# A change to a kernel

A Trainium2 kernel in raw Bass for eight cores. Each change is traced through the code before it is run; then its result is given, and at the end why.

## The inputs

From the reference program:

~~~python
kernel_name = 'mk_seq_postln_d1_jaxref_1024_9dcb24'
def setup_inputs(seed: int = 0):
    np.random.seed(seed)
    _w = jnp.asarray
    def _L0_attn_setup():
        import jax, jax.numpy as jnp
        import numpy as np
        B, S, D = (4, 2048, 1024)
        key = jax.random.key(seed)
        k1, k2 = jax.random.split(key)
        x = jax.random.normal(k1, (B, S, D), dtype=jnp.float32)
        W = jax.random.normal(k2, (2 * D, D), dtype=jnp.float32) * 0.02
        return {'x': x, 'W': W}
    _L0_attn_in = _L0_attn_setup()
    def _L0_ffn_setup():
        import jax, jax.numpy as jnp
        import numpy as np
        DIM = 1024
        def _reference_tuple_inner(x, W_r, W_k, W_v, mu_r, mu_k):
            B, T, C = x.shape
            x_prev = jnp.concatenate([jnp.zeros((B, 1, C), x.dtype), x[:, :-1, :]], axis=1)
            xr = mu_r * x + (1.0 - mu_r) * x_prev
            xk = mu_k * x + (1.0 - mu_k) * x_prev
            r = jax.nn.sigmoid(jnp.einsum('btc,dc->btd', xr, W_r))
            k = jnp.einsum('btc,dc->btd', xk, W_k)
            k_act = jnp.square(jax.nn.relu(k))
            out = r * jnp.einsum('btc,dc->btd', k_act, W_v)
            new_state = x[:, -1, :]
            return (out, new_state)
        key = jax.random.key(seed)
        ks = jax.random.split(key, 6)
        B, T, C = (8, 2048, DIM)
        x = jax.random.normal(ks[0], (B, T, C), dtype=jnp.float32)
        s = 1.0 / np.sqrt(C)
        W_r = jax.random.uniform(ks[1], (C, C), jnp.float32, -s, s)
        W_k = jax.random.uniform(ks[2], (C, C), jnp.float32, -s, s)
        W_v = jax.random.uniform(ks[3], (C, C), jnp.float32, -s, s)
        mu_r = jax.random.uniform(ks[4], (C,), jnp.float32)
        mu_k = jax.random.uniform(ks[5], (C,), jnp.float32)
        return {'x': x, 'W_r': W_r, 'W_k': W_k, 'W_v': W_v, 'mu_r': mu_r, 'mu_k': mu_k}
    _L0_ffn_in = _L0_ffn_setup()
    _d = {
        "L0_attn_x": _L0_attn_in["x"],
        "L0_attn_W": _L0_attn_in["W"],
        "L0_ffn_W_r": _L0_ffn_in["W_r"],
        "L0_ffn_W_k": _L0_ffn_in["W_k"],
        "L0_ffn_W_v": _L0_ffn_in["W_v"],
        "L0_ffn_mu_r": _L0_ffn_in["mu_r"],
        "L0_ffn_mu_k": _L0_ffn_in["mu_k"],
    }
    _x0 = _d["L0_attn_x"]
    _d["L0_attn_x"] = jax.random.normal(jax.random.fold_in(jax.random.key(seed), 1), (8, 2048, 1024), dtype=_x0.dtype)
    del _x0
    return _d
~~~

## The kernel

This version passes the check below. Parts that the changes do not touch are left out, as marked.

~~~python
import contextlib
import itertools
import numpy as np
import concourse.bass as bass
import concourse.mybir as mybir
from concourse.bass_utils import run_bass_kernel_spmd
F32 = mybir.dt.float32
BF16 = mybir.dt.bfloat16
AF = mybir.ActivationFunctionType
ALU = mybir.AluOpType
AX = mybir.AxisListType
S, D = 2048, 1024
NCH = D // 128
NQ = S // 128
EPS = 1e-5
BASE = 16_416
KB = 1024
# ... lines 18 to 24 stand in the diff
    nc = bass.Bass("TRN2", target_bir_lowering=False)
    def din(name, shape):
        return nc.dram_tensor(name, shape, F32, kind="ExternalInput").ap()
    x0_d = din("x0", [D, S])
# ... lines 29 to 39 left out
    def at(name, shape, dt, off):
        return nc.alloc_sbuf_tensor_at(name, shape, dt, offset=BASE + off, align_bytes=4).ap()
    def hilo(name, n, w, off):
        hi = at(name + "H", [128, n * w], BF16, off).rearrange("p (c w) -> p c w", w=w)
        lo = at(name + "L", [128, n * w], BF16, off + 2 * n * w).rearrange("p (c w) -> p c w", w=w)
        return hi, lo
    oA, oB, oC, oD, oE, oF, oG = 0, 32 * KB, 64 * KB, 96 * KB, 128 * KB, 160 * KB, 176 * KB
    oST = 192 * KB
    oX = oST + NST * STG_B
    oM = oX + 4 * KB
    K = [hilo("K0", 8, 512, oA), hilo("K1", 8, 512, oB), hilo("K2", 8, 512, oC), hilo("K3", 8, 512, oE)]
    V = [hilo("V0", 4, 1024, oA + 16 * KB), hilo("V1", 4, 1024, oB + 16 * KB),
# ... lines 52 to 63 stand in the diff
    def seven(name, w, off):
        return at(name, [128, 7 * w], BF16, off).rearrange("p (m w) -> p m w", w=w)
    UO = {o: (seven(f"UO{o}H", 512, o), seven(f"UO{o}L", 512, o + 7 * KB))
          for o in (oC, oC + 14 * KB, oG, oF)}
    def unit_out(u):
        return UO[oC + u % 2 * 14 * KB if u < 5 else oF if u == 7 else oG]
# ... lines 70 to 84 stand in the diff
          for i, o in enumerate([oA + 16 * KB, oA + 20 * KB, oB + 24 * KB, oB + 28 * KB, oD + 8 * KB, oD + 12 * KB])]
    IDN = at("IDN", [128, 128], F32, oM)
# ... lines 87 to 95 stand in the diff
    MV = [at(f"MV{i}", [128, 2], F32, oM + 1200 + 8 * i) for i in range(2)]
    VE = [at(f"VE{i}", [128, 1], F32, oM + 1216 + 4 * i) for i in range(2)]
    RS = [at(f"RS{i}", [128, 1], F32, oM + 1224 + 4 * i) for i in range(2)]
    NEGH = at("NEGH", [128, 1], F32, oM + 1232)
    CONST0 = nc.alloc_sbuf_tensor_at("CONST0", [128, 1], F32, offset=BASE + oM + 1236, align_bytes=4)
    nc.const_aps.register(F32, 0.0, CONST0.ap())
    NM = [at(f"NM{i}", [128, 1], F32, oM + 1240 + 4 * i) for i in range(2)]
    NB = [at(f"NB{i}", [128, 1], F32, oM + 1248 + 4 * i) for i in range(2)]
    SM = [at(f"SM{i}", [128, 1], F32, oM + 1256 + 4 * i) for i in range(2)]
    SQ = [at(f"SQ{i}", [128, 1], F32, oM + 1264 + 4 * i) for i in range(2)]
    MUR1 = at("MUR1", [128, NCH], F32, oM + 1272)
    MUK1 = at("MUK1", [128, NCH], F32, oM + 1304)
    ZERO = at("ZERO", [128, 512], F32, oX)
    PS = [nc.alloc_psum_tensor(f"ps{i}", [128, 512], F32).ap() for i in range(8)]
    stack = contextlib.ExitStack()
    def sem(name):
        return stack.enter_context(nc.semaphore(name))
    ld_c = sem("ld_c")
    ld_st = [sem(f"ld_st{i}") for i in range(NST)]
    ld_z, st_x1, st_xt = ([sem(f"{n}{i}") for i in range(2)] for n in ("ld_z", "st_x1", "st_xt"))
    st_zero, st_w = sem("st_zero"), sem("st_w")
# ... lines 117 to 123 stand in the diff
    pe_m = {m: sem(f"pe_m{m}") for m in range(1, 8)}
    v_step, v_st, v_p, v_pt = sem("v_step"), sem("v_st"), sem("v_p"), sem("v_pt")
    v_negm, v_z, v_var, v_x1 = sem("v_negm"), sem("v_z"), sem("v_var"), sem("v_x1")
    v_ut, v_w, v_mx, v_ac = sem("v_ut"), sem("v_w"), sem("v_mx"), sem("v_ac")
    v_c = {k: sem(f"v_c{k}") for k in (11, 22, 21, 12)}
    v_u = {k: sem(f"v_u{k}") for k in (2, 3, 4)}
    v_last = sem("v_last")
    v_rm, v_y, v_init = sem("v_rm"), sem("v_y"), sem("v_init")
    a_st, a_p, a_pt, a_exp, a_xt = sem("a_st"), sem("a_p"), sem("a_pt"), sem("a_exp"), sem("a_xt")
    a_w, a_mx, a_ac, a_u1, a_y = sem("a_w"), sem("a_mx"), sem("a_ac"), sem("a_u1"), sem("a_y")
    a_re, a_ka, a_sig = sem("a_re"), sem("a_ka"), sem("a_sig")
    a_sm, a_nm, a_sq = sem("a_sm"), sem("a_nm"), sem("a_sq")
    g_rs, g_nb, g_s, g_add = sem("g_rs"), sem("g_nb"), sem("g_s"), sem("g_add")
    g_step, g_zero = sem("g_step"), sem("g_zero")
    def xs(tt, cc, x):
        return "st", x0_d[cc * 128:(cc + 1) * 128, tt * 512:(tt + 1) * 512], x[0][:, cc, :], x[1][:, cc, :]
    def ws(d, h, cc, w):
        c = slice(h * 512, (h + 1) * 512)
        return "st", d[cc * 128:(cc + 1) * 128, c], w[0][:, cc, c], w[1][:, cc, c]
    CH = []
    N = {}
    def add(name, items):
        N[name] = (len(CH), len(CH) + len(items))
# ... lines 147 to 150 left out
    def mixed(x):
        tt, p = 3 - x % 16 // 4, x % 4
        add(f"m{x}", [("m", x1t_d[c * 128:(c + 1) * 128, tt * 512 + 127:tt * 512 + 640], 2 * x + e)
                      for e, c in enumerate((p + 4, p))])
    add("first", [y for cc in range(NCH) for y in (xs(0, cc, XP[0]), ws(wk_d, 0, cc, WK), ws(wk_d, 1, cc, WK))])
    add("wv", [ws(wv_d, h, cc, WV) for h in range(2) for cc in range(NCH)])
    add("x1", [xs(1, cc, XP[1]) for cc in range(NCH)])
    unit(0)
    unit(1)
    add("x2", [xs(2, cc, XP[2]) for cc in range(NCH)])
    for u in range(2, 7):
        unit(u)
    add("x3", [xs(3, cc, XP[3]) for cc in range(NCH)])
    unit(7)
    add("xq0", [xs(0, cc, XQ[0]) for cc in range(NCH)])
    add("xq2", [xs(2, cc, XQ[2]) for cc in range(NCH)])
    unit(8)
    unit(9)
    add("xq1a", [xs(1, cc, XQ[1]) for cc in range(4)])
    unit(10)
    add("xq1b", [xs(1, cc, XQ[1]) for cc in range(4, 8)])
# ... lines 172 to 175 left out
    for n in range(len(CH)):
        i = n % NST if n < N["m0"][0] else (n - N["m0"][0]) % 4
        PLACE.append(i)
        OLD.append(last.get(i))
        NTH.append(1 if OLD[n] is None else NTH[OLD[n]] + 1)
        last[i] = n
    def landed(wait, n):
        wait(ld_st[PLACE[n]], 16 * NTH[n])
    n_plain = list(itertools.accumulate(1 if c[0] == "st" else 0 for c in CH))
    def plain(n):
# ... lines 186 to 193 stand in the diff
        tt, j = ss // 4, ss % 4
        return ("V" if (j >= 2) != (tt == 3) else "K"), j % 2, tt
    def G(q):
        return q // 4 + 1
    def first(q):
        return sum(G(p) for p in ORDER[:POS[q]])
    def wid(q, g):
        return min(512, (q + 1) * 128 - g * 512)
    def before(q):
# ... lines 203 to 214 stand in the diff
        return (3 - n % 8 // 2) * 512
    PROD = {1: (2, 0), 2: (0, 1), 3: (6, 2), 4: (1, 6), 5: (3, 3), 6: (4, 4), 7: (5, 5)}
    ORDER_P = (1, 2, 6, 7, 5, 4, 3)
    QUARTERS = [(i, j, u) for u in range(2) for i, j in ((0, 0), (1, 1), (1, 0), (0, 1))]
    BANKS = (0, 1, 2, 3, 6, 7)
    BANKS8 = (4, 5, 2, 3, 6, 7, 0, 1)
    def bank(n, k):
        t = 7 * n + ORDER_P.index(k)
        return PS[BANKS[t % 6] if t < 14 else BANKS8[(t - 14) % 8]]
    def kept(wait, n):
        for i in range(3):
            wait(st_o[i], 16 * ((n - i + 2) // 3))
    def product_read(wait, n, k):
        if k == 1:
            wait(a_u1, n + 1)
        elif k in (6, 7, 5):
            wait(v_u[{6: 2, 7: 3, 5: 4}[k]], n + 1)
        else:
            wait(v_c[{2: 11, 4: 21, 3: 12}[k]], n + 1)
# ... lines 234 to 239 left out
    def pair_free(wait, x):
        if x >= 6:
            wait(v_ac, 2 * (x - 1))
        elif x >= 4:
            wait(pe_s, 40)
        elif x > 0:
            wait(v_ac, 2 * x)
        else:
            wait(v_pt, first(8) + 3)
    def sync_program(sy):
# ... lines 250 to 255 left out
        def load(n):
            if OLD[n] is not None:
# ... lines 258 to 260 left out
                elif old[0] == "m":
                    sy.wait_ge(v_mx, old[2] + 1)
                elif old[2] < 11 and OLD[n] == N[f"u{old[2]}"][0]:
# ... lines 264 to 272 left out
        def load_unit(x):
            if x < 32:
                for n in range(*N[f"m{x}"]):
                    load(n)
                return
            pair_free(sy.wait_ge, x)
            b, p = x // 4 - 8, x % 4
            t0 = (3 - b) * 512
            for e, c in enumerate((p + 4, p)):
                sy.dma_start(out=tp(x)[:, e * 512:(e + 1) * 512],
                             in_=ka_d[c * 128:(c + 1) * 128, t0:t0 + 512]).then_inc(ld_t[x % 2], 16)
# ... lines 284 to 307 left out
        def store_rows(g):
# ... lines 309 to 313 left out
            for h in range(2):
                c = slice(h * 512, (h + 1) * 512)
# ... lines 316 to 319 left out
        sy.dma_start(out=IDN, in_=ident_d).then_inc(ld_c, 16)
        sy.dma_start(out=MASK, in_=mask_d).then_inc(ld_c, 16)
        sy.dma_start(out=MUR, in_=mur_d).then_inc(ld_c, 16)
        sy.dma_start(out=MUK, in_=muk_d).then_inc(ld_c, 16)
        for n in range(12, N["xq2"][0] + 5):
            load(n)
# ... lines 326 to 351 stand in the diff
            elif q == 11:
                loads(N["u10"][0], N["xq1b"][0] + 1)
            elif q == 10:
                loads(*N["u11"])
            elif q == 9:
                sy.wait_ge(pe_s, first(8) + 3)
# ... lines 358 to 360 left out
                for i in range(2):
                    sy.wait_ge(st_xt[i], 16 * (POS[11] + 1))
                sy.wait_ge(st_zero, 32)
                load_unit(0)
                load_unit(1)
                load_slot(0, 5, ld_w[0])
            elif q == 8:
                sy.wait_ge(st_w, 32 * 12)
                load_slot(0, 6, ld_wg)
                load_unit(2)
                load_slot(0, 2, ld_wg)
            elif q == 7:
                load_unit(3)
            elif q == 5:
                for i in range(2):
                    sy.wait_ge(st_xt[i], 16 * (POS[7] + 1))
                load_unit(4)
        for x in (5, 6, 7):
            load_unit(x)
        for b in range(12):
            s = b // 4
            for u in range(2):
                y, t = 4 * b + 4 + 2 * u, 2 * (b - 8) + u
                def refill(y):
                    x = y + 4 if y + 4 < 32 else y + 2
                    if 32 <= x < 48 or y + 4 < 32:
                        if x == 8:
                            for i in range(2):
                                sy.wait_ge(st_xt[i], 16 * 16)
                        if x == 32:
                            kept(sy.wait_ge, 32)
                        load_unit(x)
                def store(k):
                    store_out(8 * b + k)
                    if k in (0, 2, 3, 5, 6) and b % 4 < 3:
                        i = 5 * (b % 4) + (0, 2, 3, 5, 6).index(k)
                        if i == 0 and b == 0:
                            sy.wait_ge(pe_pv, 40)
                            sy.wait_ge(pe_s, 40)
                        elif i == 0:
                            sy.wait_ge(pe_m[3], 8)
                        elif i == 10 and b == 2:
# ... lines 403 to 435 left out
    def gpsimd_program(gp):
        done = [0]
        def step(ins):
            ins.then_inc(g_step, 1)
            done[0] += 1
            gp.wait_ge(g_step, done[0])
        def load_z(q):
            gp.dma_start(out=Z[POS[q] % 2], in_=xtok_d[q * 128:(q + 1) * 128, :]).then_inc(ld_z[POS[q] % 2], 16)
# ... lines 444 to 455 left out
        def sums(x):
# ... lines 457 to 465 left out
            elif x == 5:
                gp.wait_ge(v_pt, 40)
# ... lines 468 to 494 left out
        for m, q in enumerate(ORDER):
# ... lines 496 to 500 left out
            gp.wait_ge(v_x1, m + 1)
            gp.dma_start(out=x1_d[q * 128:(q + 1) * 128, :], in_=Z[m % 2]).then_inc(st_x1[m % 2], 16)
            for i in range(2):
                gp.wait_ge(a_xt, 2 * m + i + 1)
                dst = x1t_d[i * 512:(i + 1) * 512, (q + 1) * 128:(q + 2) * 128].rearrange("(c p) s -> p c s", p=128)
                gp.dma_start(out=dst, in_=XTS[i].rearrange("p (c s) -> p c s", s=128)).then_inc(st_xt[i], 16)
# ... lines 507 to 529 left out
    def tensor_program(te):
        def triple(out, a, b, at_first, at_last):
            te.matmul(out, a[0], b[0], start=at_first, stop=False)
            te.matmul(out, a[0], b[1], start=False, stop=False)
            return te.matmul(out, a[1], b[0], start=False, stop=at_last)
        def staged(n):
            te.wait_ge(v_st, plain(n))
        for cc in range(NCH):
            staged(3 * cc + 1)
            for j in range(8):
                if j == 4:
                    staged(3 * cc + 2)
                c = slice(j * 128, (j + 1) * 128)
                mm = triple(PS[j], (WK[0][:, cc, c], WK[1][:, cc, c]),
                            (XP[0][0][:, cc, :], XP[0][1][:, cc, :]), cc == 0, cc == NCH - 1)
                if cc == NCH - 1:
                    mm.then_inc(pe_p, 1)
        for ss in range(2, 16):
            kind, h, tt = proj(ss)
            for cc in range(NCH):
                if ss < 4:
                    staged(N["wv"][0] + 8 * (ss - 2) + cc)
                elif ss % 4 == 0:
                    staged(N[f"x{tt}"][0] + cc)
                for j in range(4):
                    if cc == 0:
                        te.wait_ge(v_p, 4 * (ss - 2) + j + 1)
                    x = XP[tt]
                    if kind == "K":
                        c = slice((4 * h + j) * 128, (4 * h + j + 1) * 128)
                        a = (WK[0][:, cc, c], WK[1][:, cc, c])
                        b = (x[0][:, cc, :], x[1][:, cc, :])
                    else:
                        a = tuple(y[:, cc, j * 128:(j + 1) * 128] for y in x)
                        b = tuple(y[:, cc, h * 512:(h + 1) * 512] for y in WV)
# ... lines 565 to 606 stand in the diff
            m, w = PROD[k]
            turn = 7 * n + ORDER_P.index(k)
            ps = bank(n, k)
            if 0 in parts:
                if k == 1 and n in (0, 8, 16):
                    te.wait_ge(ld_w[s], 32 * (5 if s == 0 else 7))
                elif k == 6 and u == 0:
                    te.wait_ge(v_ac, 8 * b + 8)
                elif k == 4 and n == 0:
                    te.wait_ge(ld_wg, 32 * 2)
                if turn < 4:
                    te.wait_ge(a_exp, 40)
                elif turn < 6:
                    te.wait_ge(v_z, 16)
                elif turn in (14, 15):
                    te.wait_ge(a_xt, 32)
                else:
                    old = turn - (6 if turn < 14 else 8)
                    product_read(te.wait_ge, old // 7, ORDER_P[old % 7])
            ac = AC[b % 2]
            for t in range(2 if s == 0 else 1):
                for p in parts:
                    if k in (1, 2) and u == 0 and t == 0:
                        te.wait_ge(v_ac, 8 * b + 2 * p + 1)
                    if s == 0:
                        c = slice((2 * u + t) * 128, (2 * u + t + 1) * 128)
                        mm = triple(ps[:, t * 256:(t + 1) * 256], (W[s][w][:, 0, p, c], W[s][w][:, 1, p, c]),
                                    (ac[p][0][:, m, :], ac[p][1][:, m, :]), t + p == 0, t + p == 4)
                    else:
                        c = slice(u * 128, (u + 1) * 128)
                        mm = triple(ps, (ac[p][0][:, m, c], ac[p][1][:, m, c]),
                                    (W[s][w][:, 0, p, :], W[s][w][:, 1, p, :]), p == 0, p == 3)
# ... lines 639 to 660 stand in the diff
                    ph, pl = pt[:, j * 128:(j + 1) * 128], pt[:, w + j * 128:w + (j + 1) * 128]
                    vh, vl = V[g][0], V[g][1]
                    beg, end = g == 0 and j == 0, g == n - 1 and j == nj - 1
                    te.matmul(PS[6], ph, vh[:, j, 0:512], start=beg, stop=False)
                    te.matmul(PS[7], ph, vh[:, j, 512:1024], start=beg, stop=False)
                    te.matmul(PS[6], ph, vl[:, j, 0:512], start=False, stop=False)
                    te.matmul(PS[7], ph, vl[:, j, 512:1024], start=False, stop=False)
                    te.matmul(PS[6], pl, vh[:, j, 0:512], start=False, stop=end)
# ... lines 669 to 678 stand in the diff
                for k in ORDER_P:
                    product(2 * b + u, k, (3,) if b == u == 0 and k in (1, 2) else (0, 1, 2, 3))
                    if b == 0 and u == 0 and k == 3:
                        flip_x(LAST, 0)
                        flip_x(LAST, 1)
    def vector_program(ve):
        done = [0]
        def step(ins):
            ins.then_inc(v_step, 1)
            done[0] += 1
            ve.wait_ge(v_step, done[0])
        def minus(out, high, full):
            return ve.scalar_tensor_tensor(out, high, -1.0, full, op0=ALU.mult, op1=ALU.add)
        def low_st(a, b):
            for n in range(a, b):
                _, _, hi, lo = CH[n]
                ve.wait_ge(a_st, plain(n))
                minus(lo, hi, STG[PLACE[n]][:, 0:512]).then_inc(v_st, 1)
        def low_p(ss):
            kind, h, tt = proj(ss)
            for j in range(4):
                ve.wait_ge(a_p, 4 * ss + j + 1)
                ps = PS[(ss % 2) * 4 + j]
                if kind == "K":
                    minus(K[tt][1][:, 4 * h + j, :], K[tt][0][:, 4 * h + j, :], ps).then_inc(v_p, 1)
                else:
                    c = slice(h * 512, (h + 1) * 512)
                    minus(V[tt][1][:, j, c], V[tt][0][:, j, c], ps).then_inc(v_p, 1)
        def flat(t, a, b):
            return t[:, a:b, :].rearrange("p m w -> p (m w)")
        def unit_parts(u):
            n = N[f"u{u}"][0]
            return tuple(STG[PLACE[n + k]][:, 0:512] for k in range(4)) + unit_out(u)
        def weight_1(u):
            n = N[f"u{u}"][0]
# ... lines 714 to 720 left out
            step(ve.tensor_tensor(UT[:, 0:512], b12, b11, op=ALU.subtract))
            ve.tensor_tensor(UT[:, 512:1024], b22, UT[:, 0:512], op=ALU.subtract).then_inc(v_ut, 1)
            for m, f in enumerate((b11, b21, b22)):
                ve.wait_ge(a_w, 5 * u + m + 1)
                minus(ol[:, m, :], oh[:, m, :], f)
            ve.wait_ge(v_ut, 2 * u + 1)
            ve.wait_ge(a_w, 5 * u + 4)
            step(minus(flat(ol, 3, 5), flat(oh, 3, 5), UT))
        def weight_2(u):
# ... lines 730 to 734 left out
            minus(flat(ol, 5, 7), flat(oh, 5, 7), UT).then_inc(v_w, 1)
        def weight_unit(u):
            weight_1(u)
            weight_2(u)
        ve.memset(NEGH, -0.5)
        ve.memset(CONST0.ap(), 0.0).then_inc(v_init, 1)
        low_st(0, 34)
        low_p(0)
        low_p(1)
        low_st(34, 40)
        low_p(2)
        low_st(40, 48)
# ... lines 747 to 750 left out
        low_st(*N["x2"])
# ... lines 752 to 762 left out
        low_st(*N["x3"])
# ... lines 764 to 767 left out
        low_st(*half("xq0", 0, 4))
        low_p(14)
        low_st(*half("xq0", 4, 8))
        low_p(15)
        def row_max(q, g):
# ... lines 773 to 790 stand in the diff
            for h in range(2):
                st = ve.bn_stats(BN[:, 6 * h:6 * h + 6], src[:, h * 512:(h + 1) * 512])
            step(st)
            step(ve.bn_aggr(MV[m % 2], BN))
            ve.tensor_scalar_add(VE[m % 2], MV[m % 2][:, 1:2], eps).then_inc(v_var, 1)
        def normal(m, buf):
            ve.wait_ge(g_rs, m + 1)
            return ve.tensor_scalar(buf, buf, MV[m % 2][:, 0:1], RS[m % 2],
                                    op0=ALU.subtract, op1=ALU.mult)
        def attn_rows(q):
            m = POS[q]
            ve.wait_ge(ld_z[m % 2], 16 * (m // 2 + 1))
            ve.wait_ge(pe_pv, first(q) + G(q))
            z = Z[m % 2]
            ve.scalar_tensor_tensor(z[:, 0:512], PS[6], RZ[m % 2], z[:, 0:512],
                                    op0=ALU.mult, op1=ALU.add)
            ve.scalar_tensor_tensor(z[:, 512:1024], PS[7], RZ[m % 2], z[:, 512:1024],
                                    op0=ALU.mult, op1=ALU.add).then_inc(v_z, 1)
        def attn_stats(q):
            ve.wait_ge(v_z, POS[q] + 1)
            variance(POS[q], Z[POS[q] % 2], EPS / 4)
        def mix(x):
            mu1 = MUK1 if x < 16 else MUR1
            for e, n in enumerate(range(*N[f"m{x}"])):
# ... lines 815 to 819 left out
        def low_unit(x):
            hi, lo = AC[x // 4 % 2][x % 4]
            ve.wait_ge(a_ac, 2 * x + 1)
            minus(flat(lo, 0, 3), flat(hi, 0, 3), tp(x)[:, 0:768]).then_inc(v_ac, 1)
            ve.wait_ge(a_ac, 2 * x + 2)
            minus(flat(lo, 3, 7), flat(hi, 3, 7), su(x)).then_inc(v_ac, 1)
# ... lines 826 to 861 stand in the diff
                weight_unit(8)
            if q in MIXES:
                mix(MIXES[q])
# ... lines 865 to 867 left out
        def u2(n):
# ... lines 869 to 872 left out
            add_up(SN[1], SN[0], bank(n, 6), v_u[2])
        def u3(n):
# ... lines 875 to 878 left out
            add_up(SN[2], SN[1], bank(n, 7), v_u[3])
        def u4(n):
            ve.wait_ge(v_u[3], n + 1)
            add_up(SN[1], SN[1], bank(n, 5), v_u[4])
        def quarter(b, k):
# ... lines 884 to 886 left out
            if o == 1:
                ve.wait_ge(pe_pv, 40)
            elif 3 <= o < 67:
                ve.wait_ge(st_o[o % 3], 16 * (o // 3))
            elif o >= 67:
# ... lines 892 to 897 left out
            add_up(OUT[o % 3], SN[{11: 0, 22: 2, 21: 2, 12: 1}[c]], bank(n, {11: 2, 22: 5, 21: 4, 12: 3}[c]), v_c[c])
# ... lines 899 to 904 left out
        def early(g, j, sums):
            ve.wait_ge(ld_x1[g % NROW], 16 * (g // NROW + 1))
            c = slice(j * 512, (j + 1) * 512)
            rr, x1 = RR[g % NROW][:, c], X1[g % NROW][:, c]
            step(ve.tensor_tensor(OUT[1 + j], rr, sums, op=ALU.mult))
            step(ve.tensor_tensor(x1, x1, OUT[1 + j], op=ALU.add))
        def late(g, j, ps):
            c = slice(j * 512, (j + 1) * 512)
# ... lines 913 to 915 left out
        for b in range(12):
            for u in range(2):
                n, k, y = 2 * b + u, 4 * u, 4 * b + 4 + 2 * u
                if n == 0:
# ... lines 920 to 923 left out
                    normal(15, Z[1]).then_inc(v_x1, 1)
# ... lines 925 to 964 left out
    def scalar_program(sc):
        def high_st(a, b):
            for n in range(a, b):
                landed(sc.wait_ge, n)
                sc.copy(CH[n][2], STG[PLACE[n]][:, 0:512]).then_inc(a_st, 1)
        def high_p(ss):
            kind, h, tt = proj(ss)
            for j in range(4):
                sc.wait_ge(pe_p, 4 * ss + j + 1)
                ps = PS[(ss % 2) * 4 + j]
                if kind == "K":
                    sc.copy(K[tt][0][:, 4 * h + j, :], ps).then_inc(a_p, 1)
                else:
                    sc.copy(V[tt][0][:, j, h * 512:(h + 1) * 512], ps).then_inc(a_p, 1)
        def flat(t, a, b):
            return t[:, a:b, :].rearrange("p m w -> p (m w)")
        def weight_unit(u):
            n = N[f"u{u}"][0]
            oh = unit_out(u)[0]
            if u == 8:
                sc.wait_ge(pe_s, first(12) + 4)
            elif u > 8 or u == 6:
                sc.wait_ge(st_w, 32 * u)
            elif 2 <= u < 5:
                sc.wait_ge(st_w, 32 * (u - 1))
            for m, k in enumerate((0, 2, 3)):
                landed(sc.wait_ge, n + k)
                sc.copy(oh[:, m, :], STG[PLACE[n + k]][:, 0:512]).then_inc(a_w, 1)
            for h in range(2):
                sc.wait_ge(v_ut, 2 * u + h + 1)
                sc.copy(flat(oh, 3 + 2 * h, 5 + 2 * h), UT).then_inc(a_w, 1)
        sc.wait_ge(v_init, 1)
        sc.copy(SM[0], NEGH)
        high_st(0, 34)
        high_p(0)
        high_p(1)
        high_st(34, 40)
        high_p(2)
        high_st(40, 48)
# ... lines 1004 to 1007 left out
        high_st(*N["x2"])
# ... lines 1009 to 1021 left out
        high_st(*N["x3"])
# ... lines 1023 to 1027 left out
        high_st(*half("xq0", 0, 4))
        high_p(14)
        high_st(*half("xq0", 4, 8))
        high_p(15)
        def expo(q, g):
# ... lines 1033 to 1061 stand in the diff
            for e, n in enumerate(range(*N[f"m{x}"])):
                cc = x % 4 + 4 * (1 - e)
                landed(sc.wait_ge, n)
                sc.activation(out=tp(x)[:, e * 512:(e + 1) * 512], in_=STG[PLACE[n]][:, 1:513],
                              func=AF.Identity, scale=mu[:, cc:cc + 1]).then_inc(a_mx, 1)
        def high_pieces(x):
            b, p = x // 4, x % 4
            if x == 0:
                turned(sc.wait_ge, first(7) - 1)
                turned(sc.wait_ge, first(7) - 2)
            elif x == 1:
                sc.wait_ge(pe_pv, first(8) + 3)
            elif x == 4:
                sc.wait_ge(pe_s, 40)
            elif x == 7:
                sc.wait_ge(pe_pv, 40)
            elif b >= 2 and p == 0:
# ... lines 1079 to 1083 left out
            sc.copy(flat(AC[b % 2][p][0], 0, 3), tp(x)[:, 0:768]).then_inc(a_ac, 1)
        def high_sums(x):
            sc.wait_ge(g_s, x + 1)
            sc.copy(flat(AC[x // 4 % 2][x % 4][0], 3, 7), su(x)).then_inc(a_ac, 1)
        def high_unit(x):
# ... lines 1089 to 1124 stand in the diff
                weight_unit(8)
            if q in MIXES:
                high_pieces(MIXES[q])
        scale(4)
        scale(5)
        def copy_u1(n):
# ... lines 1131 to 1133 left out
            sc.copy(SN[0], bank(n, 1)).then_inc(a_u1, 1)
        def finish(b, k):
# ... lines 1136 to 1143 left out
            elif b < 8:
                sc.activation(out=t, in_=t, func=AF.Sigmoid).then_inc(a_sig, 1)
        def stats(m):
# ... lines 1147 to 1155 left out
            sc.activation(out=x1, in_=x1, func=AF.Identity, accum_out=SM[m % 2]).then_inc(a_sm, 1)
            sc.wait_ge(a_sm, g + 1)
            sc.activation(out=NM[m % 2], in_=SM[m % 2], func=AF.Identity, scale=-1.0 / D).then_inc(a_nm, 1)
            sc.wait_ge(a_nm, g + 1)
            sc.activation(out=RR[g % NROW], in_=x1, func=AF.Square, bias=NM[m % 2],
                          accum_out=SQ[m % 2]).then_inc(a_sq, 1)
        def rows(m):
            x1 = X1[(m - 16) % NROW]
            sc.wait_ge(g_nb, m - 15)
            sc.activation(out=x1, in_=x1, func=AF.Identity, bias=NB[m % 2], scale=RS[m % 2]).then_inc(a_y, 1)
        for b in range(12):
            for u in range(2):
# ... lines 1168 to 1174 left out
                if b < 8:
                    finish(b, k)
                    if y + 2 < 32:
                        scale(y + 2)
                    high_unit(y + 1)
                    finish(b, k + 1)
# ... lines 1181 to 1187 stand in the diff
                if n > 16:
                    stats(m)
                if y < 48:
                    high_unit(y + 1)
# ... lines 1192 to 1206 left out
def kernel(L0_attn_x, L0_attn_W, L0_ffn_W_r, L0_ffn_W_k, L0_ffn_W_v, L0_ffn_mu_r, L0_ffn_mu_k):
# ... lines 1208 to 1214 left out
    if not _NC_CACHE:
        _NC_CACHE.append(build_program())
# ... lines 1217 to 1222 left out
    return np.stack([np.asarray(r["y"]) for r in res.results], axis=0).astype(np.float32)
~~~

## The check

Each version is built for the chip and then run in the instruction-level simulator with its race detector on. The run must end, and the outputs must be finite and agree with the reference within bounds. A version can fail by a data race, a semaphore race, a deadlock, NaN or inf, wrong values, a read of memory that it has not written, or a refusal by the build. The simulator fills memory that was never written with NaN and refuses most reads of bytes that still belong to an earlier tile.

## Change 1, to the kernel above

~~~diff
--- before.py
+++ after.py
@@ -18,7 +18,7 @@
 NST = 5
 NROW = 6
 STG_B = 513 * 4 + 12
-ORDER = [15, 3, 14, 2, 13, 1, 12, 0, 11, 10, 9, 8, 7, 6, 5, 4]
+ORDER = [15, 3, 14, 2, 13, 1, 0, 12, 11, 10, 9, 8, 7, 6, 5, 4]
 LAST = ORDER[-1]
 POS = {q: p for p, q in enumerate(ORDER)}
 def build_program():
@@ -52,12 +52,13 @@
          hilo("V2", 4, 1024, oC + 16 * KB), hilo("V3", 4, 1024, oF)]
     WK, WV = hilo("WK", 8, 1024, oD), hilo("WV", 8, 1024, oE)
     XP = [hilo("XP0", 8, 512, oF), hilo("XP1", 8, 512, oG), hilo("XP2", 8, 512, oF), hilo("XP3", 8, 512, oG)]
-    XQ = [hilo("XQ0", 8, 512, oE + 16 * KB), hilo("XQ1", 8, 512, oE + 16 * KB),
-          hilo("XQ2", 8, 512, oE), XP[3]]
+    XQ = [hilo("XQ0", 8, 512, oE + 16 * KB), hilo("XQ1", 8, 512, oE),
+          hilo("XQ2", 8, 512, oE + 16 * KB), XP[3]]
     STG = [at(f"STG{i}", [128, 513], F32, oST + i * STG_B) for i in range(NST)]
     PROB = at("PROB", [128, 2048], F32, oD)
+    PROBS = at("PROBS", [128, 512], F32, oD + 28 * KB)
     PH = [at(f"PH{i}", [128, 1024], BF16, o) for i, o in enumerate([oD + 24 * KB, oD + 26 * KB, oST + 4 * STG_B])]
-    PT = [at(f"PT{i}", [128, 1024], BF16, oD + 8 * KB + i * 2 * KB) for i in range(2)]
+    PT = [at(f"PT{i}", [128, 1024], BF16, o) for i, o in enumerate([oD + 8 * KB, oD + 10 * KB, oD + 30 * KB])]
     Z = [at(f"Z{i}", [128, 1024], F32, oD + 12 * KB + i * 4 * KB) for i in range(2)]
     XTS = [at(f"XTS{i}", [128, 512], F32, oD + 20 * KB + i * 2 * KB) for i in range(2)]
     UT = at("UT", [128, 1024], F32, oX)
@@ -70,15 +71,15 @@
     def slots(name, offs):
         return [at(f"{name}{m}", [128, 4096], BF16, o).rearrange("p (h c w) -> p h c w", h=2, w=512)
                 for m, o in enumerate(offs)]
-    WA = slots("WA", [oE, oE + 8 * KB, oG + 8 * KB, oF + 8 * KB, oF, oC, oG])
+    WA = slots("WA", [oE + 16 * KB, oE + 24 * KB, oG + 8 * KB, oF + 8 * KB, oF, oC, oG])
     WB = slots("WB", [oA, oA + 8 * KB, oD + 16 * KB, oA + 24 * KB, oA + 16 * KB, oB + 24 * KB, oD + 8 * KB])
     W = [WA, WB, WA]
     AC = [[(seven(f"AC{b}{p}H", 256, o), seven(f"AC{b}{p}L", 256, o + 3584)) for p, o in enumerate(offs)]
           for b, offs in enumerate([[oD + 24 * KB, oC + 8 * KB, oC + 15 * KB, oC + 22 * KB],
-                                    [oE + 16 * KB, oE + 23 * KB, oB + 8 * KB, oB + 15 * KB]])]
+                                    [oE, oE + 7 * KB, oB + 8 * KB, oB + 15 * KB]])]
     TP = [at(f"TP{i}", [128, 1024], F32, o) for i, o in enumerate([oD + 4 * KB, oB, oB + 4 * KB])]
     SU = [at(f"SU{i}", [128, 1024], F32, o) for i, o in enumerate([oX, oD])]
-    SN = [at(f"SN{i}", [128, 512], F32, o) for i, o in enumerate([oE + 30 * KB, oC + 29 * KB, oD + 4 * KB])]
+    SN = [at(f"SN{i}", [128, 512], F32, o) for i, o in enumerate([oE + 14 * KB, oC + 29 * KB, oD + 4 * KB])]
     OUT = [at(f"OUT{i}", [128, 512], F32, o) for i, o in enumerate([oD + 6 * KB, oB + 22 * KB, oST + 4 * STG_B])]
     RR = [at(f"RR{i}", [128, 1024], F32, oA + o * KB) for i, o in enumerate([0, 4, 24, 28, 8, 12])]
     X1 = [at(f"X1_{i}", [128, 1024], F32, o)
@@ -87,9 +88,9 @@
     MASK = at("MASK", [128, 128], F32, oM + 512)
     MUR = at("MUR", [128, NCH], F32, oM + 1024)
     MUK = at("MUK", [128, NCH], F32, oM + 1056)
-    NEGM = at("NEGM", [128, 1], F32, oM + 1088)
+    NEGM = [at(f"NEGM{i}", [128, 1], F32, oM + 1088 + 4 * i) for i in range(3)]
     MX4 = at("MX4", [128, 4], F32, oM + 1104)
-    Z4 = at("Z4", [128, 4], F32, oM + 1120)
+    Z4 = [at(f"Z4_{i}", [128, 4], F32, oM + (1120, 1336, 1352)[i]) for i in range(3)]
     ZC = at("ZC", [128, 1], F32, oM + 1136)
     RZ = [at(f"RZ{i}", [128, 1], F32, oM + 1140 + 4 * i) for i in range(2)]
     BN = at("BN", [128, 12], F32, oM + 1152)
@@ -117,7 +118,7 @@
     ld_w = [sem(f"ld_w{i}") for i in range(3)]
     ld_wg = sem("ld_wg")
     ld_t = [sem(f"ld_t{i}") for i in range(2)]
-    ld_pt = [sem(f"ld_pt{i}") for i in range(2)]
+    ld_pt = [sem(f"ld_pt{i}") for i in range(3)]
     st_o = [sem(f"st_o{i}") for i in range(3)]
     ld_r, ld_x1, st_y = ([sem(f"{n}{i}") for i in range(NROW)] for n in ("ld_r", "ld_x1", "st_y"))
     pe_p, pe_s, pe_t, pe_pv = sem("pe_p"), sem("pe_s"), sem("pe_t"), sem("pe_pv")
@@ -186,8 +187,7 @@
         return n_plain[n]
     def half(name, a, b):
         return N[name][0] + a, N[name][0] + b
-    CASTS = {11: N["xq1a"], 10: N["xq1b"]}
-    WITHIN = {(12, 1): half("xq2", 0, 4), (12, 3): half("xq2", 4, 8)}
+    CASTS = {13: half("xq2", 4, 8), 11: N["xq1a"], 10: N["xq1b"]}
     UNITS = {11: 9, 10: 10, 9: 11}
     MIXES = {ORDER[11 + x]: x for x in range(4)}
     def proj(ss):
@@ -203,12 +203,43 @@
         return ORDER[POS[q] - 1] if POS[q] > 0 else None
     def after(q):
         return ORDER[POS[q] + 1] if POS[q] < 15 else None
+    FIRST = [(15, 0), (15, 1), (15, 2), (15, 3), (3, 0)]
+    SCORES = {15: [(14, 0), (14, 1)], 3: [(14, 2), (14, 3), (2, 0)], 14: [(13, 0), (13, 1)],
+              2: [(13, 2), (13, 3), (1, 0), (0, 0)], 13: [(12, 0), (12, 1)], 1: [(12, 2), (12, 3)],
+              0: [(11, 0)], 12: [(11, 1), (11, 2)], LAST: []}
+    for q in range(11, LAST, -1):
+        SCORES[q] = [(q - 1, g) for g in range(G(q - 1))]
+    def ended(blocks):
+        return [c for c, g in blocks if g == G(c) - 1]
+    def place(q, g):
+        w = wid(q, g)
+        return PS[g][:, 0:w] if q > 3 else PS[4][:, 256:384] if q == 0 else PS[4][:, 0:w]
+    def prob(q, g):
+        w = wid(q, g)
+        return PROB[:, g * 512:g * 512 + w] if q > 3 else PROBS[:, 256:384] if q == 0 else PROBS[:, 0:w]
+    def there(q, g):
+        if q == 0:
+            return 2
+        p = before(q)
+        while p is not None and (G(p) <= g or (p > 3) != (q > 3)):
+            p = before(p)
+        return p
+    PTI, NPT, OLDPT, PHI, OLDPH, lastt, lasth = [], [], [], [], [], {}, {}
+    for k in range(40):
+        i = k % 3 if k < first(11) else k % 2
+        j = k % 2 if k < first(7) else 2
+        PTI.append(i)
+        OLDPT.append(lastt.get(i))
+        NPT.append(1 if OLDPT[k] is None else NPT[OLDPT[k]] + 1)
+        PHI.append(j)
+        OLDPH.append(lasth.get(j))
+        lastt[i], lasth[j] = k, k
     def turned(wait, k):
-        wait(ld_pt[k % 2], 16 * (k // 2 + 1))
-    def ph(k):
-        return PH[k % 2] if k < first(7) else PH[2]
+        wait(ld_pt[PTI[k]], 16 * NPT[k])
     def t_x(q, i):
         return 2 * POS[q] + i
+    def t_bank(q, i):
+        return PS[5] if POS[q] < 4 else PS[4 + i]
     def stage(n):
         return n // 8
     def tokens(n):
@@ -326,26 +357,26 @@
         def turn(q, g):
             k, w = first(q) + g, wid(q, g)
             sy.wait_ge(v_pt, k + 1)
-            if k >= 2:
-                sy.wait_ge(pe_pv, k - 1)
-            sy.dma_start_transpose(out=PT[k % 2][:, 0:2 * w].rearrange("p (c s) -> p c s", s=128),
-                                   in_=ph(k)[:, 0:2 * w]).then_inc(ld_pt[k % 2], 16)
+            if OLDPT[k] is not None:
+                sy.wait_ge(pe_pv, OLDPT[k] + 1)
+            sy.dma_start_transpose(out=PT[PTI[k]][:, 0:2 * w].rearrange("p (c s) -> p c s", s=128),
+                                   in_=PH[PHI[k]][:, 0:2 * w]).then_inc(ld_pt[PTI[k]], 16)
         def loads(a, b):
             for n in range(a, b):
                 load(n)
         for q in ORDER:
             for g in range(G(q)):
-                if (q, g) == (12, 3):
+                if (q, g) == (13, 3):
                     loads(*half("xq2", 5, 8))
                 elif (q, g) == (11, 2):
                     loads(*half("xq1a", 1, 4))
                 elif (q, g) == (10, 2):
                     loads(*half("xq1b", 1, 4))
                 turn(q, g)
-            if q == 12:
-                loads(*N["u8"])
-            elif q == 0:
-                loads(N["u9"][0], N["xq1a"][0] + 1)
+            if q == 13:
+                loads(N["u8"][0], N["u9"][0] + 1)
+            elif q == 12:
+                loads(N["u9"][0] + 1, N["xq1a"][0] + 1)
                 sy.wait_ge(pe_pv, first(12) + 4)
                 for m in (4, 3):
                     load_slot(0, m, ld_w[0])
@@ -565,42 +596,37 @@
                     mm = triple(PS[(ss % 2) * 4 + j], a, b, cc == 0, cc == NCH - 1)
                     if cc == NCH - 1:
                         mm.then_inc(pe_p, 1)
-        def scores(q, blocks):
-            if q == 11 and 0 in blocks:
-                staged(N["xq2"][1] - 1)
-            elif q == 7 and 0 in blocks:
-                staged(N["xq1b"][1] - 1)
-            elif q == 3:
-                staged(N["xq0"][1] - 1)
-            x = XQ[q // 4]
-            c = slice((q % 4) * 128, (q % 4 + 1) * 128)
-            for g in blocks:
-                w = wid(q, g)
-                if q < 15:
-                    te.wait_ge(a_exp, exp_before(q, g))
-                elif g < 3:
+        def scores(blocks):
+            for q, g in blocks:
+                if (q, g) in ((11, 0), (7, 0), (3, 0)):
+                    staged(N[{11: "xq2", 7: "xq1b", 3: "xq0"}[q]][1] - 1)
+                x = XQ[q // 4]
+                c = slice((q % 4) * 128, (q % 4 + 1) * 128)
+                w, p = wid(q, g), there(q, g)
+                if p is not None:
+                    te.wait_ge(a_exp, first(p) + g + 1)
+                elif q == 15 and g < 3:
                     te.wait_ge(v_p, 60)
                 else:
                     te.wait_ge(v_p, 64)
                 for dc in range(NCH):
-                    mm = triple(PS[g][:, 0:w], (x[0][:, dc, c], x[1][:, dc, c]),
+                    mm = triple(place(q, g), (x[0][:, dc, c], x[1][:, dc, c]),
                                 (K[g][0][:, dc, 0:w], K[g][1][:, dc, 0:w]), dc == 0, dc == NCH - 1)
                 mm.then_inc(pe_s, 1)
-        def exp_before(q, g):
-            p = before(q)
-            while G(p) <= g:
-                p = before(p)
-            return first(p) + g + 1
         def flip_x(q, i):
             e = t_x(q, i)
             te.wait_ge(v_x1, POS[q] + 1)
-            if e < 2:
+            if e == 0:
                 te.wait_ge(v_p, 64)
+            elif POS[q] < 4 or (POS[q] == 4 and i == 1):
+                te.wait_ge(a_xt, e - i if POS[q] == 4 else e)
+            elif POS[q] == 4:
+                te.wait_ge(a_exp, first(0) + 1)
             else:
                 te.wait_ge(a_xt, e - 1)
             for j in range(4):
                 c = i * 512 + j * 128
-                mm = te.transpose(PS[4 + e % 2][:, j * 128:(j + 1) * 128], Z[POS[q] % 2][:, c:c + 128], IDN)
+                mm = te.transpose(t_bank(q, i)[:, j * 128:(j + 1) * 128], Z[POS[q] % 2][:, c:c + 128], IDN)
             mm.then_inc(pe_t, 1)
         def product(n, k, parts=(0, 1, 2, 3)):
             s, u, b = stage(n), n % 2, n // 2
@@ -639,22 +665,26 @@
             if 3 in parts:
                 mm.then_inc(pe_m[k], 1)
         te.wait_ge(ld_c, 64)
-        scores(15, range(4))
+        scores(FIRST)
         for q in ORDER:
             n = G(q)
-            prev, nxt = before(q), after(q)
+            prev = before(q)
             if q == LAST:
                 product(0, 1, (0, 1, 2))
                 product(0, 2, (0, 1, 2))
+            elif q in (3, 2):
+                scores(SCORES[q][0:2])
+                flip_x(prev, 0)
+                scores(SCORES[q][2:])
             else:
-                scores(nxt, range(G(nxt)))
+                scores(SCORES[q])
             for g in range(n):
                 if g == n - 1 and q < 15 and n > 1:
                     flip_x(prev, 0)
                 if g == 0 and q < 15:
                     te.wait_ge(v_z, POS[q])
                 turned(te.wait_ge, first(q) + g)
-                pt = PT[(first(q) + g) % 2]
+                pt = PT[PTI[first(q) + g]]
                 w = wid(q, g)
                 nj = w // 128
                 for j in range(nj):
@@ -669,10 +699,9 @@
                     mm = te.matmul(PS[7], pl, vh[:, j, 512:1024], start=False, stop=end)
                     if j == nj - 1:
                         mm.then_inc(pe_pv, 1)
-                    if n == 1 and j == nj - 1:
+                    if q in (1, 0) and j == nj - 1:
                         flip_x(prev, 0)
-                        flip_x(prev, 1)
-                    elif g == n - 1 and n > 1 and j == 0 and q < 15:
+                    if g == n - 1 and j == (nj - 1 if POS[q] < 8 else 0) and q < 15:
                         flip_x(prev, 1)
         for b in range(12):
             for u in range(2):
@@ -773,18 +802,19 @@
             w = wid(q, g)
             ve.wait_ge(pe_s, first(q) + g + 1)
             if g == G(q) - 1:
-                d = PS[g][:, w - 128:w]
+                d = place(q, g)[:, w - 128:w]
                 step(ve.tensor_tensor(d, d, MASK, op=ALU.add))
-            step(ve.reduce_max(MX4[:, g:g + 1], PS[g][:, 0:w], axis=AX.X))
+            step(ve.reduce_max(MX4[:, g:g + 1], place(q, g), axis=AX.X))
         def neg_max(q):
-            ve.reduce_max(NEGM, MX4[:, 0:G(q)], axis=AX.X, negate=True).then_inc(v_negm, 1)
+            ve.reduce_max(NEGM[POS[q] % 3], MX4[:, 0:G(q)], axis=AX.X, negate=True).then_inc(v_negm, 1)
         def low_p_t(q, g):
             k, w = first(q) + g, wid(q, g)
             ve.wait_ge(a_pt, k + 1)
-            minus(ph(k)[:, w:2 * w], ph(k)[:, 0:w], PROB[:, g * 512:g * 512 + w]).then_inc(v_pt, 1)
+            h = PH[PHI[k]]
+            minus(h[:, w:2 * w], h[:, 0:w], prob(q, g)).then_inc(v_pt, 1)
         def inv_sum(q):
             ve.wait_ge(a_exp, first(q) + G(q))
-            step(ve.reduce_sum(ZC, Z4[:, 0:G(q)], axis=AX.X))
+            step(ve.reduce_sum(ZC, Z4[POS[q] % 3][:, 0:G(q)], axis=AX.X))
             step(ve.tensor_scalar_mul(ZC, ZC, 2.0))
             step(ve.reciprocal(RZ[POS[q] % 2], ZC))
         def variance(m, src, eps):
@@ -826,36 +856,40 @@
         ve.wait_ge(ld_c, 64)
         for mu, mu1 in ((MUR, MUR1), (MUK, MUK1)):
             step(ve.tensor_scalar(mu1, mu, -1.0, 1.0, op0=ALU.mult, op1=ALU.add))
-        for g in range(4):
-            row_max(15, g)
-        neg_max(15)
+        def low_probs(q, a, b):
+            for g in range(a, min(b, G(q))):
+                low_p_t(q, g)
+        for c, g in FIRST:
+            row_max(c, g)
+            if c in ended([(c, g)]):
+                neg_max(c)
+        low_probs(15, 0, 2)
         for q in ORDER:
             prev, nxt = before(q), after(q)
+            early = nxt is not None and nxt not in ended(SCORES[q])
             if prev is not None:
                 attn_rows(prev)
-            low_p_t(q, 0)
-            if G(q) > 1:
-                low_p_t(q, 1)
-            if prev is not None:
                 attn_stats(prev)
             inv_sum(q)
-            if nxt is not None:
-                row_max(nxt, 0)
-            if prev is not None:
+            low_probs(q, 2, 4)
+            if early:
+                low_probs(nxt, 0, 2)
+            if q == 13:
+                low_st(*half("xq2", 0, 4))
+            for i, (c, g) in enumerate(SCORES[q]):
+                if i > 0 and q in UNITS:
+                    (weight_1, weight_2)[i - 1](UNITS[q])
+                row_max(c, g)
+                if i == 0 and prev is not None:
+                    normal(POS[prev], Z[POS[prev] % 2]).then_inc(v_x1, 1)
+                if c in ended([(c, g)]):
+                    neg_max(c)
+            if q == LAST:
                 normal(POS[prev], Z[POS[prev] % 2]).then_inc(v_x1, 1)
-            if nxt is not None:
-                for g in range(1, G(nxt)):
-                    if q in UNITS and g < 3:
-                        (weight_1, weight_2)[g - 1](UNITS[q])
-                    row_max(nxt, g)
-                neg_max(nxt)
             if prev in MIXES:
                 low_unit(MIXES[prev])
-            for g in range(1, G(q)):
-                if g > 1:
-                    low_p_t(q, g)
-                if (q, g) in WITHIN:
-                    low_st(*WITHIN[q, g])
+            if nxt is not None and not early:
+                low_probs(nxt, 0, 2)
             if q in CASTS:
                 low_st(*CASTS[q])
             if q == 12:
@@ -1033,29 +1067,24 @@
             w = wid(q, g)
             if g == 0:
                 sc.wait_ge(v_negm, POS[q] + 1)
-            p = before(q)
-            while p is not None and G(p) <= g:
-                p = before(p)
+            p = there(q, g)
             if p is not None:
                 sc.wait_ge(v_pt, first(p) + g + 1)
-            sc.activation(out=PROB[:, g * 512:g * 512 + w], in_=PS[g][:, 0:w], func=AF.Exp,
-                          bias=NEGM, scale=1.0, accum_out=Z4[:, g:g + 1]).then_inc(a_exp, 1)
+            sc.activation(out=prob(q, g), in_=place(q, g), func=AF.Exp, bias=NEGM[POS[q] % 3], scale=1.0,
+                          accum_out=Z4[POS[q] % 3][:, g:g + 1]).then_inc(a_exp, 1)
         def high_p_t(q, g):
             k, w = first(q) + g, wid(q, g)
             sc.wait_ge(a_exp, k + 1)
-            if k >= first(7):
-                turned(sc.wait_ge, k - 1)
-            elif k >= 2:
-                turned(sc.wait_ge, k - 2)
+            if OLDPH[k] is not None:
+                turned(sc.wait_ge, OLDPH[k])
             if k == first(7):
                 sc.wait_ge(v_w, 12)
-            sc.copy(ph(k)[:, 0:w], PROB[:, g * 512:g * 512 + w]).then_inc(a_pt, 1)
-        def rows_t(q):
-            for i in range(2):
-                sc.wait_ge(pe_t, t_x(q, i) + 1)
-                if q < 15:
-                    sc.wait_ge(st_xt[i], 16 * POS[q])
-                sc.copy(XTS[i], PS[4 + i]).then_inc(a_xt, 1)
+            sc.copy(PH[PHI[k]][:, 0:w], prob(q, g)).then_inc(a_pt, 1)
+        def rows_t(q, i):
+            sc.wait_ge(pe_t, t_x(q, i) + 1)
+            if q < 15:
+                sc.wait_ge(st_xt[i], 16 * POS[q])
+            sc.copy(XTS[i], t_bank(q, i)).then_inc(a_xt, 1)
         def scale(x):
             mu = MUK if x < 16 else MUR
             pair_free(sc.wait_ge, x)
@@ -1089,36 +1118,40 @@
             high_pieces(x)
             high_sums(x)
         sc.wait_ge(ld_c, 64)
-        for g in range(4):
-            expo(15, g)
+        def high_probs(q, a, b):
+            for g in range(a, min(b, G(q))):
+                high_p_t(q, g)
+        def softmax(blocks, nxt):
+            chunks = ended(blocks)
+            if nxt is not None and nxt not in chunks:
+                high_probs(nxt, 0, 2)
+            for c in chunks:
+                for g in range(G(c)):
+                    expo(c, g)
+                    if c == nxt and g == min(1, G(c) - 1):
+                        high_probs(c, 0, 2)
+        softmax(FIRST, 15)
         for q in ORDER:
-            prev, nxt = before(q), after(q)
-            high_p_t(q, 0)
-            if G(q) > 1:
-                high_p_t(q, 1)
+            prev = before(q)
+            high_probs(q, 2, 4)
             if prev in MIXES:
                 high_sums(MIXES[prev])
             if q in UNITS:
                 weight_unit(UNITS[q])
-            for g in range(2):
-                if nxt is not None and g < G(nxt):
-                    expo(nxt, g)
-            if q == 12:
-                sc.wait_ge(pe_s, first(12) + 4)
-                high_st(*WITHIN[12, 1])
-            for g in range(2, 4):
-                if g < G(q):
-                    high_p_t(q, g)
-                if (q, g) in WITHIN:
-                    high_st(*WITHIN[q, g])
-                if nxt is not None and g < G(nxt):
-                    expo(nxt, g)
+            if q in (3, 2):
+                rows_t(prev, 0)
+            softmax(SCORES[q], after(q))
+            if q == 13:
+                sc.wait_ge(pe_s, first(0) + 1)
+                high_st(*half("xq2", 0, 4))
             if q in MIXES:
                 scale(MIXES[q])
             if prev is not None:
-                rows_t(prev)
+                if q not in (3, 2):
+                    rows_t(prev, 0)
+                rows_t(prev, 1)
             if q == 11:
-                sc.wait_ge(pe_s, first(0) + 1)
+                sc.wait_ge(pe_s, first(12) + 4)
             if q in CASTS:
                 high_st(*CASTS[q])
             if q == 12:
@@ -1181,7 +1214,8 @@
                     if y + 3 < 32:
                         scale(y + 3)
                     if n == 0:
-                        rows_t(LAST)
+                        rows_t(LAST, 0)
+                        rows_t(LAST, 1)
                     finish(b, k + 2)
                     finish(b, k + 3)
                     continue
~~~

### Trace

1. Diff inventory, in order.
- ORDER swaps 0 and 12.
- XQ1 goes to oE and XQ2 to oE+16K. PROBS is new at oD+28K, and a third PT at oD+30K.
- WA0/WA1 go to oE+16K/24K, AC[1] p0/p1 to oE/oE+7K, SN0 to oE+14K.
- NEGM becomes three buffers, Z4 three, ld_pt three.
- CASTS gains 13 and WITHIN goes. The FIRST/SCORES tables, `place`, `prob`, `there`, the PTI/PHI tables and `t_bank` (PS[4], PS[5]) arrive.
- Sync: turn slots, xq2/u8/u9 load points. Tensor: score order and flip waits. Vector and scalar: loops reordered to match.

2. Positions: 15:0, 3:1, 14:2, 2:3, 13:4, 1:5, 0:6, 12:7, 11:8, down to 4:15. `first`: 15→0, 3→4, 14→5, 2→9, 13→10, 1→14, 0→15, 12→16, 11→20, 10→23, 7→32; the total is 40. Reading FIRST and then SCORES in ORDER gives 15(4), 3, 14(4), 2, 13(4), 1, 0, 12(4), 11(3) and onward. This is exactly `first` order, so pe_s and a_exp counts match their meaning.

3. Space. oM = 196608+10320+4096 = 211024. Z4_2 ends at oM+1368 = 212392; with BASE 16416 that is 228808, below 229376. Z4_1 starts at 1336, where MUK1 (1304+32) ends. NEGM ends at 1100, before MX4 at 1104. No overlap.

4. Do the moved XQ buffers overwrite live data? XQ2 lies over XQ0, last read by score (0,0). Scalar does `sc.wait_ge(pe_s, first(0) + 1)` = 16 before `high_st(*half("xq2", 0, 4))`, and vector's low half follows a_st. XQ1 lies over K3, last read by (12,3), and `sc.wait_ge(pe_s, first(12) + 4)` = 20 precedes the q=11 cast. AC[1] and SN0 now lie over XQ1, as before; x==4 waits pe_s 40. WA0/WA1 still replace XQ2. Their load lines are not printed, though the neighbouring wait `pe_s, first(8) + 3` covers XQ2's last read.

5. PROBS and PT[2] in WK's old space: their first writes follow pe_s and v_pt, after every projection matmul. AC[0][0] covers oD+24K..31K, overlapping both. PT[2] is last used by k=17. high_pieces(0) waits for turns 30 and 31, and turn 31 was issued only after pe_pv 30, so the read of PT[2] is over.

6. PT slots: k=0,1,2,0,... up to k=19 (slot 1), then k=20→0 (old 18) and k=21→1 (old 19). `sy.wait_ge(pe_pv, OLDPT[k] + 1)` gives 19 and 20, and NPT counts per slot. No two DMAs on one ld_pt are in flight together, because the earlier one must have been waited on by TensorE. PH: k=32 has no old, and the `v_w` 12 wait remains.

7. NEGM reuse after three positions: neg_max(0), position 6, replaces position 3's. inv_sum(2) at the start of q=2 waited a_exp 10, so that reader has finished. Position 7 replaces position 4's; inv_sum(13) preceded it. Z4 follows the same chain through v_negm. MX4: 14's groups 0,1 and then 2,3 have no other chunk between them, and likewise 13 and 12.

8. Deadlock, first trips. q=3, TensorE: (14,2), (14,3), then flip_x(15,0) needs v_x1 1. Vector issues normal after row_max(14,2), whose score precedes the flip. rows_t(15,0) follows, and (2,0) needs a_exp 5, issued in softmax(FIRST). flip_x(15,1) needs a_xt 1. q=14: flip_x(3,0) needs a_xt 2 and flip_x(3,1) a_xt 3; scalar runs rows_t(15,1) and then rows_t(3,0). Both are met.

9. Middle trip, q=13. Sync stops before turn 13 for xq2 chunks 5..7, whose slots hold chunks 0..2. Scalar reaches their cast after high_probs k=12,13,14, needing turns 10, 11 and 12, all issued. Vector releases them after low_probs(1). The u8 and u9[0] loads reuse the slots of chunks 3..7, cast at the end of q=13 with turn 13 already issued. They close without turn 14.

10. q=1, 0, 12. flip_x(13,0) into PS[4] waits a_exp 16; flip_x(13,1) waits a_xt 8. Both come from scalar's q=2 and q=13. Vector's low_probs(0) needs a_pt 16, which needs turn 13. high_p_t k=17 needs turn 15, which needs v_pt 16 and pe_pv 13. Score (11,0) needs xq2 staged and a_exp 17, the latter issued in q=1. At q=12, expo(11,*) and turns 18, 19 come before u8's weights. The last trip, q=4, has SCORES empty, and normal is issued by `if q == LAST`. No cycle was found.

11. PS[4] during q=2. SCORES[2] is (13,2),(13,3),(1,0),(0,0). `place(1,0)` is PS[4][:,0:256] and `place(0,0)` is PS[4][:,256:384]: disjoint columns, one bank, all four quadrants. What orders score (0,0) against the readers of (1,0)? `there(0,0)` returns 2, so TensorE waits `a_exp` ≥ first(2)+1 = 10. `there(1,0)` also reaches 2, again 10. So after pe_s reaches 15, TensorE issues the 24 matmuls of (0,0) at once. Vector, released by that same pe_s 15, runs `ve.tensor_tensor(d, d, MASK, op=ALU.add)` on PS[4][:,128:256], reading and writing, and then a reduce_max over 0:256. Nothing separates them.

12. Could vector be held off by something else? Between `normal` of chunk 14, which gives the v_x1 that flip_x(14,0) waits for, and row_max(1,0) it has only row_max(13,3) and neg_max(13), whose scores precede flip_x(14,0) and (1,0). It is normally waiting at pe_s 15 when (0,0) begins. The PSUM page of the Trainium skill says that a TensorE write with a VectorE access in one bank and quadrant collides even at disjoint columns, and calls for guarding by bank rather than address.

13. A second pair. After neg_max(1) scalar may run expo(1,0), reading PS[4][:,0:256], while vector runs the mask add of (0,0) in PS[4][:,256:384]. scalar waits only v_negm 6 and v_pt 10. Again there is no order, and the same skill page names ScalarE with VectorE as a colliding pair.

14. Are bytes or accumulation bits damaged otherwise? (1,0) has finished accumulating when (0,0) starts with start=True, so clearing the bank's bits loses no sum. A check by bytes alone would find nothing here. The transposes avoid the bank: PS[5] up to position 3, then PS[4] after a_exp 16.

15. Weighing. Buffers, counts and waits close elsewhere; the one open fault is bank 4 shared by chunks 1 and 0, reached at q=2 on nearly any schedule. The forecast is a PSUM bank conflict reported as a race. The doubt is whether the detector judges by bank or by byte.

Verdict before the run: it fails with a data race (chance of passing: 42 in 100).

### Result

The version failed with a data race.

~~~text
PsumBankConflict: PSUM bank conflict (core 0): DVE READ(ps4) and the earlier PE WRITE(ps4) both use PSUM bank 4, partitions 0-31, and nothing orders them: the earlier instruction is PE instruction #2149 and engine DVE is only synchronized with PE instructions through #2126.
Prior Instruction I-4117 :  PE Matmult out=[dt.float32@ps4_set+256:[[512, 128], [1, 128]]] in=[dt.bfloat16@K0L_44_set+3584:[[4096, 128], [1, 128]], dt.bfloat16@XQ0H_71_set+3584:[[4096, 128], [1, 128]]] start_tensor_calc=False stop_tensor_calc=False tile_size=(128, 128) tile_position=(0, 0) 
Current Instruction I-9111 : DVE TensorTensor out=[dt.float32@ps4_set+128:[[512, 128], [1, 128]]] in=[dt.float32@ps4_set+128:[[512, 128], [1, 128]], dt.float32@MASK_157_set:[[128, 128], [1, 128]]] op=AluOpType.add  update:S[v_step]++1
~~~

## Trying a fix

Steps 11 and 13 found this fault: I-4117 is score (0,0), the PE write at `ps4` column 256, and I-9111 is the mask add of chunk 1 at column 128. PE #2149 lies past the #2126 known to DVE. Score (0,0) must wait for `a_exp` 15, which also closes the scalar pair.

~~~diff
--- before.py
+++ after.py
@@ -605,5 +605,5 @@
                 w, p = wid(q, g), there(q, g)
                 if p is not None:
-                    te.wait_ge(a_exp, first(p) + g + 1)
+                    te.wait_ge(a_exp, first(1 if q == 0 else p) + g + 1)
                 elif q == 15 and g < 3:
                     te.wait_ge(v_p, 60)
~~~

`expo(1, 0)` makes `a_exp` 15 after the mask add and maximum of chunk 1, so score (0,0) and its readers follow every reader of (1,0). The risk is a deadlock at q=2. It should not arise: vector issues `neg_max(1)` before it waits for pe_s 16, and scalar needs only v_negm 6, v_pt 10, turn 9 and the flip issued before (1,0). `there` stays at 2, since `expo(0, 0)` must not wait for v_pt 15. Left-out load waits remain a smaller risk. Chance of passing: 83 in 100.

The patched version deadlocked.

~~~text
DeadlockException: Deadlock detected!
simulate(): machine quiescent with 5 timeline(s) still parked — deadlock:
  Core 0: ACT waits for SP, SP waits for DVE, DVE waits for ACT.
  Core 0: ACT is stuck at I-11386 (EventSemaphore, just before kernel.py:1082): ld_pt0 (Sem120) is 208 and must be >= 224. SP I-580 (DmaTransposeAnt, kernel.py:362) would add 16, but comes 8 instructions after I-572, where SP is stuck; 3 more instructions would add to it.
  Core 0: SP is stuck at I-572 (EventSemaphore, just before kernel.py:297): v_mx (Sem165) is 0 and must be >= 1. DVE I-9527 (TensorScalarPtr, kernel.py:848) would add 1, but comes 3 instructions after I-9524, where DVE is stuck; 63 more instructions would add to it.
[cut]
~~~

### A second try, on top of the first

The bank conflict is gone; a deadlock that it hid now shows. `ld_pt0` ≥ 224 is the fourteenth use of slot 0, turn 32. ACT needs it in `high_p_t(7, 1)`, since `PHI` gives k=33 and k=32 the same `PH[2]`. SP stands before turn 32, in `load_unit(2)` after q=8, wanting v_mx 1. DVE gives that in `mix(0)`, likely fed by `scale(0)`. Change 1 put `low_probs(nxt, 0, 2)`, which needs a_pt 34, before `mix`, and `high_probs` before `scale`. The message is cut, but the ring is complete. `load_unit(3)` after q=7 closes the same ring through `mix(1)` and turn 34. Each load must follow the next chunk's turns. Moving the loads keeps the new softmax order.

~~~diff
--- before.py
+++ after.py
@@ -399,7 +399,8 @@
                 sy.wait_ge(st_w, 32 * 12)
                 load_slot(0, 6, ld_wg)
-                load_unit(2)
                 load_slot(0, 2, ld_wg)
             elif q == 7:
+                load_unit(2)
+            elif q == 6:
                 load_unit(3)
             elif q == 5:
~~~

Turn 32 now precedes the wait on `mix(0)`, and turn 34 the wait on `mix(1)`. Unit 2 is still loaded before `scale(2)` at q=6 and unit 3 before `scale(3)` at q=5, and the order of the `load(n)` calls, hence every `NTH` count, stays. `load_unit(4)` after q=5 waits only for `mix(2)` of q=6, whose turn 36 is already issued. The left-out Pool waits around `sums`, and a race later in the kernel that neither run reached, are the remaining risks. Chance of passing: 80 in 100.

The patched version passed the check.

The runs confirm that a_exp 15 removes the bank conflict and that the moved loads open the ring; the moves of units 2 and 3 were not tested apart, and the patched version was not run on a chip. The patch cures both faults. It gives up overlap: (0,0) no longer runs beside chunk 1's mask add and exponential, and the two units are issued a chunk later.

"scalar needs only v_negm 6, v_pt 10" is false: it also waits for turn 8, in `high_p_t(13, 0)`, and for `st_xt[0]` 32, in `rows_t(14, 0)`. "Each load must follow the next chunk's turns" says too much: following turn 32, or turn 34, is enough. "waits only for `mix(2)`" omits the printed `st_xt` waits of 208. `scale(0)` feeding `mix(0)` was a marked guess at left-out lines.

## Why change 1 failed

Two engines must be ordered per PSUM bank and quadrant; the PSUM page of the Trainium skill says so, and disjoint columns do not help. Before the change each score block in a bank waited through `exp_before` for the exponential of the bank's previous block, so that bank's readers had finished. The change kept this rule by column for chunk 0 but not by bank.

The second rule concerns an in-order engine that feeds itself through another. A transpose that ScalarE waits for must not stand on SP behind a load that waits for later work of VectorE, when VectorE first needs ScalarE's copy. Before the change both engines did `scale(0)` and `mix(0)` at the end of trip 8 and began on the high and low halves of chunk 7's probabilities only in trip 7, so the load's wait was met first.

A chip would be harmed by the first fault: the page measured a collision error, with wrong reads and mostly dropped writes, for TensorE writing against VectorE at disjoint columns (the case with a VectorE write on one host only).

The trace in hindsight. The forecast was right on the first fault. Step 11 decided it: it named bank 4, the shared wait a_exp 10, pe_s 15 and the mask add on 128:256.

The trace missed the second fault. Step 10 ends with "No cycle was found" and step 15 says that waits close elsewhere, but the second run deadlocked. Step 6 noted that k=32 has no old use of its buffer; it did not ask about k=33, which shares `PH[2]` with it, and the trace did not walk the loads after q=8 and q=7 against the new place of `high_probs` and `low_probs`.

Step 9 has one slip: it says chunks 3..7 are "cast at the end of q=13", but chunk 3 belongs to `half("xq2", 0, 4)`, cast earlier in that trip. Its conclusion is unaffected. Steps 4 and 9 lean partly on load lines that are left out.

The first result settles step 15's doubt: between two engines in PSUM the detector judges by bank and partitions, not by byte. Step 13's second pair, expo(1,0) against the mask add of (0,0), was never reported. The patched version orders it too, since (0,0) now follows expo(1,0).

To carry over. When a change packs two score blocks into disjoint columns of one PSUM bank, look for a wait that holds the second block's matmuls until VectorE and ScalarE have finished with the first. A semaphore that only says the first block was written does not give that order. When a change moves work earlier in an engine's order, walk every wait that stands between it and the next trip on each other engine, the loads included.
